# A change to a kernel

A Trainium2 kernel in raw Bass for eight cores. Each change is traced through the code before it is run; then its result is given, and at the end why.

## The inputs

From the reference program:

~~~python
kernel_name = 'mk_seq_preln_d1_jaxref_1024_e4e988'
~~~

The reference program's inputs, by name, type and shape, before any split over the cores:

~~~text
L0_attn_x: float32 [8, 2048, 1024]
L0_attn_Wq: float32 [1024, 1024]
L0_attn_bq: float32 [1024]
L0_attn_Wk: float32 [1024, 1024]
L0_attn_bk: float32 [1024]
L0_attn_Wv: float32 [1024, 1024]
L0_attn_bv: float32 [1024]
L0_attn_Wo: float32 [1024, 1024]
L0_attn_bo: float32 [1024]
L0_attn_g1: float32 [1024]
L0_attn_be1: float32 [1024]
L0_attn_W1: float32 [1024, 4096]
L0_attn_b1: float32 [4096]
L0_attn_W2: float32 [4096, 1024]
L0_attn_b2: float32 [1024]
L0_attn_g2: float32 [1024]
L0_attn_be2: float32 [1024]
L0_ffn_fast_b: float32 [16, 16]
L0_ffn_w_fc: float32 [4096, 1024]
L0_ffn_w_proj: float32 [1024, 4096]
L0_ffn_u: float32 [4096, 16]
L0_ffn_v: float32 [16, 1024]
L0_ffn_gate: float32 []
~~~

## The kernel

This version passes the check below. Parts that the changes do not touch are left out, as marked.

~~~python
import contextlib
import numpy as np
import concourse.bass as bass
import concourse.mybir as mybir
from concourse.bass_utils import run_bass_kernel_spmd
F32 = mybir.dt.float32
BF16 = mybir.dt.bfloat16
AF = mybir.ActivationFunctionType
ALU = mybir.AluOpType
AX = mybir.AxisListType
S, D, FF, NH, HD = 2048, 1024, 4096, 16, 64
ND, NF, NT = D // 128, FF // 128, S // 128
# ... lines 13 to 18 left out
BLOCKS = ["A11", "A12", "N22", "S1", "S3", "S2", "S4"]
PLACE = {"A11": 0, "S1": 1, "S3": 2, "A12": 3, "S2": 4, "S4": 5, "N22": 6}
NB = len(BLOCKS)
STEPS = {"W1": NF, "FC": NF, "W2": 16, "PJ": 8}
SLOTS = {"W1": 2 * NF, "FC": NF, "W2": 16, "PJ": 8}
STAGES = []
for _kind, _g in [("W1", 0), ("W2", 0), ("W1", 1), ("W2", 1), ("FC", 0), ("PJ", 0),
                  ("W1", 2), ("W2", 2), ("FC", 1), ("PJ", 1), ("W1", 3), ("W2", 3),
                  ("FC", 2), ("PJ", 2), ("FC", 3), ("PJ", 3)]:
    if _kind in ("W1", "FC"):
        STAGES.append((_kind, _g, 0, STEPS[_kind]))
    else:
        for _h in range(2):
            STAGES.append((_kind, _g, _h, STEPS[_kind]))
RING0 = [sum(SLOTS[st[0]] for st in STAGES[:k]) for k in range(len(STAGES) + 1)]
STEP0 = [sum(st[3] for st in STAGES[:k]) for k in range(len(STAGES) + 1)]
MAIN0 = [NF * sum(1 for st in STAGES[:k] if st[0] in ("W1", "FC")) for k in range(len(STAGES) + 1)]
HALF0 = [4 * sum(1 for st in STAGES[:k] if st[0] in ("W2", "PJ")) for k in range(len(STAGES) + 1)]
def stage_of(kind, g, h=0):
    return next(k for k, st in enumerate(STAGES) if st[:3] == (kind, g, h))
# ... lines 39 to 55 stand in the diff
    if k + 1 >= len(STAGES) or STAGES[k + 1][0] not in ("W1", "FC"):
        return []
    steps = (7, 9, 11, 13) if STAGES[k][0] == "W2" else (3, 4, 5, 6)
    return [4 * steps.index(i) + n for n in range(4)] if i in steps else []
def pair0(k):
    return MAIN0[k] // 2
def fc_pairs(k, m):
# ... lines 63 to 68 stand in the diff
    def __init__(self, eng, sem):
        self.eng, self.sem, self.n = eng, sem, 0
    def after(self, ins):
        ins.then_inc(self.sem, 1)
        self.n += 1
        self.eng.wait_ge(self.sem, self.n)
# ... lines 75 to 78 left out
    def need(self, n):
        self.eng.wait_ge(self.sem, n)
def build_program():
    nc = bass.Bass("TRN2", target_bir_lowering=False)
    def ext(name, shape):
        return nc.dram_tensor(name, shape, F32, kind="ExternalInput").ap()
# ... lines 85 to 98 left out
    w1s_d = nc.dram_tensor("w1s", [NF // 2, 128, NB, 1024], BF16).ap()
    w2s_d = nc.dram_tensor("w2s", [2, NF // 2, 128, 2, 2, 512], BF16).ap()
    fcs_d = nc.dram_tensor("fcs", [NF // 2, 128, 2, 2048], BF16).ap()
    pjs_d = nc.dram_tensor("pjs", [2, NF // 4, 128, 4, 4, 128], BF16).ap()
    a_d = nc.dram_tensor("a_res", [S, D], F32).ap()
    x1_d = nc.dram_tensor("x1_res", [S, D], F32).ap()
# ... lines 105 to 107 left out
    with contextlib.ExitStack() as ctx:
        en = ctx.enter_context
        def sem(name):
            return en(nc.semaphore(name))
        T_t = en(nc.sbuf_tensor("T", [128, 16384], F32))
        H_t = en(nc.sbuf_tensor("H", [128, 16384], F32))
        R_t = en(nc.sbuf_tensor("R", [128, 19456], F32))
# ... lines 115 to 117 left out
        b1c = en(nc.sbuf_tensor("b1c_s", [128, NF], F32))
        vfb = en(nc.sbuf_tensor("vfb", [128, ND * 32], BF16))
        fbt = en(nc.sbuf_tensor("fbt_s", [16, 16], F32))
        col = en(nc.sbuf_tensor("col", [128, 336], F32))
# ... lines 122 to 127 left out
        bn6, mv, nmu = col[:, 248:260], col[:, 260:262], col[:, 262:263]
# ... lines 129 to 131 left out
        bnh = col[:, 274:298]
# ... lines 133 to 139 left out
        def bank(b):
            return ps[:, b * 512:(b + 1) * 512]
        def bankb(b):
            return psb[:, b * 1024:(b + 1) * 1024]
        def R(o, n=1024):
            return R_t[:, o:o + n]
        def Rb(o, n=1024):
            return R_t[:, o:o + n].bitcast(BF16)
# ... lines 148 to 152 left out
        WST = [R(8192), R(9216)]
# ... lines 154 to 157 left out
        WB = dict(A11=WST[0][:, 0:512], A12=WST[0][:, 512:1024], A21=WST[1][:, 0:512],
                  N22=WST[1][:, 512:1024], S1=WST[1][:, 512:1024], S3=WST[1][:, 0:512],
                  S2=WST[0][:, 0:512], S4=WST[0][:, 512:1024])
# ... lines 161 to 163 left out
        Qb, BQ, KVT = R(12288), R(17408), R(14336)
        PJST = [R(15360, 512), R(15872, 512)]
        Wo = H_t[:, 0:8192]
        M_h, M_l = Hb[:, 16384:24576], Hb[:, 24576:32768]
        XO = [R(14336), R(12288)]
        PO = [R(16384), R(17408)]
        QN = R(9216)
        BO, G1, BE1 = (H_t[:, 4096 + 1024 * j:5120 + 1024 * j] for j in range(3))
        RINGb = [Rb(1024 * j) for j in range(NR)]
        G2, BE2, B2, SCROW = R(4096), R(5120), R(6144), R(7168)
        UT, UST = Rb(17920, 256), Rb(17664, 192)
# ... lines 175 to 181 stand in the diff
        PJ2 = [R(12288), R(18432)]
        PH0 = [R(8192 + 512 * t, 512) for t in range(4)]
        PH1 = [R(10240 + 512 * t, 512) for t in range(4)]
        ZH = [Rb(8192 + 512 * t, 512) for t in range(4)]
        ZL = [Rb(10240 + 512 * t, 512) for t in range(4)]
        X2 = [R(12288), R(18432)]
        ZT = R(13312)
# ... lines 189 to 195 stand in the diff
            return w[:, k * 1024:(k + 1) * 1024]
        def token_block(k, name, l, c):
            g = STAGES[k][1]
# ... lines 199 to 201 left out
                return T4[:, l, c + up, g * GS + hf:g * GS + hf + 256]
            cg = comb_group(k)
            n = ("T2", "T3", "T4").index(name)
# ... lines 205 to 210 stand in the diff
        pw_in = [sem(f"pw_in{j}") for j in range(4)]
        pw_hi, pw_split = sem("pw_hi"), sem("pw_split")
        w1_in, b_hi, b_split, b_sum = ([sem("w1_in0"), sem("w1_in1")], sem("b_hi"),
# ... lines 214 to 227 left out
        q_hi, q_lo, bq_in, bq_ok = sem("q_hi"), sem("q_lo"), sem("bq_in"), sem("bq_ok")
# ... lines 229 to 236 left out
        pe_step, tmp_ok, hp, half_ev = sem("pe_step"), sem("tmp_ok"), sem("hp"), sem("half_ev")
        pe_part, part_ok, sum_ok, comb_ok = (sem("pe_part"), sem("part_ok"), sem("sum_ok"),
                                             sem("comb_ok"))
        fc_comb, fc_part = sem("fc_comb"), sem("fc_part")
        frow_in, u_in, scr_out, scr_in, spj_ok = (sem("frow_in"), sem("u_in"), sem("scr_out"),
                                                  sem("scr_in"), sem("spj_ok"))
        fs_in, fc_abs, fc_tern, fc_tr, fc_ot = ([sem("fs_in0"), sem("fs_in1")], sem("fc_abs"),
                                                sem("fc_tern"), sem("fc_tr"), sem("fc_ot"))
        fcs_out = [sem("fcs_out0"), sem("fcs_out1")]
# ... lines 246 to 248 left out
        us_ok, u_tr, u_ev, ut_out = sem("us_ok"), sem("u_tr"), sem("u_ev"), sem("ut_out")
# ... lines 250 to 252 left out
        l_xb, l_v1, l_rs1, l_x1, l_v2, l_rs2, l_z, l_zh, l_zl = (
            sem("l_xb"), sem("l_v1"), sem("l_rs1"), sem("l_x1"), sem("l_v2"), sem("l_rs2"),
            sem("l_z"), sem("l_zh"), sem("l_zl"))
        t2_mm, t2_ok, y_tile = sem("t2_mm"), sem("t2_ok"), sem("y_tile")
        dve_own, act_own, pool_own = sem("dve_own"), sem("act_own"), sem("pool_own")
        def wait_tile(eng, j):
            eng.wait_ge(td[j % 2], sum(16 if m < NT else 32 for m in range(2 - j % 2, j + 1, 2)))
        def wait_z1(eng, g):
            wait_tile(eng, NT + 4 * g + 2)
            wait_tile(eng, NT + 4 * g + 3)
        def wait_all_blocks(eng):
            for b in range(3):
                eng.wait_ge(b_out[b], 16 * len(range(b, NB * NT, 3)))
# ... lines 266 to 271 stand in the diff
                PIECES += [(kind, g, h, t) for t in range(4)]
        def y_stores_before(q, b):
            return sum(1 for j in range(q) if j % 3 == b and PIECES[j][0] == "PJ")
        def prog_sync(sy):
# ... lines 276 to 358 left out
            for s in range(NT):
                next_w2(2 * s)
                next_w2(2 * s + 1)
                if s == 12:
                    sy.wait_ge(m_mm, 2 * ND)
                    for nm, dst in (("bo", BO), ("g1", G1), ("be1", BE1)):
                        sy.dma_start(out=dst, in_=row(nm)).then_inc(orow_in, 16)
# ... lines 366 to 372 left out
            def load_ring(n):
                kind, h, i = ring_src[n]
                b = n % NR
                if kind == "W1":
                    m, e = i // 4, i % 4
                    nb = 2 if e < 3 else 1
                    src = w1s_d[m, :, 2 * e:2 * e + nb].rearrange("p b f -> p (b f)")
                    dst = RINGb[b][:, 0:1024 * nb]
                elif kind == "W2":
                    src, dst = w2s_d[h, i].rearrange("p a l c -> p (a l c)"), RINGb[b]
                elif kind == "FC":
                    w = 2048 if i % 2 else 1792
                    src, dst = fcs_d[i // 2, :, i % 2, 0:w], RINGb[b][:, 0:w]
                else:
                    src, dst = pjs_d[h, i].rearrange("p j a c -> p (j a c)"), RINGb[b]
                sy.dma_start(out=dst, in_=src).then_inc(ring_in[b], 16)
            sy.wait_ge(kq_mm, 4 * NT)
            sy.wait_ge(ws_split, NF)
# ... lines 391 to 404 left out
            def load_fc(i):
                if i >= 2:
                    sy.wait_ge(fc_tern, i - 1)
# ... lines 408 to 416 stand in the diff
                j, q = m // 4, m % 4
                sy.dma_start(out=PJ2[m % 2],
# ... lines 419 to 428 left out
            for k, (kind, g, h, ns) in enumerate(STAGES):
                if k == 1:
                    sy.wait_ge(pe_step, RING0[1])
# ... lines 432 to 437 left out
                if k == 2:
                    sy.wait_ge(scr_out, 16)
                    sy.dma_start(out=SCROW, in_=scr_d.unsqueeze(0).partition_broadcast(128)
                                 ).then_inc(scr_in, 16)
                for i in range(ns):
                    per = SLOTS[kind] // ns
                    for n in range(RING0[k] + per * i, RING0[k] + per * (i + 1)):
                        if n + NR < RING0[-1]:
                            nk = ring_src[n + NR][0]
# ... lines 447 to 454 stand in the diff
                                    sy.wait_ge(pjs_out[b], 16 * 16)
                            sy.wait_ge(pe_step, n + 1)
                            load_ring(n + NR)
                    m = fc_slab(k, i)
                    if m is not None:
                        if m == 0:
                            sy.wait_ge(tr_lo, 2 * NT + 1)
# ... lines 462 to 468 stand in the diff
                        sy.wait_ge(fc_abs, 2 * NF)
                        for c in range(4):
                            sy.dma_start(out=UF[:, c].rearrange("p (i r) -> p i r", r=16),
                                         in_=u_d.rearrange("(i p) r -> i p r", p=128)
                                         [8 * c:8 * c + 8].transpose([1, 0, 2])).then_inc(u_in, 16)
                    m = pj_slab(k, i)
                    if m is not None:
                        if m == 0:
                            sy.wait_ge(l_z, 4)
# ... lines 478 to 482 left out
                            load_pj(m + 2)
                        if m:
# ... lines 485 to 498 stand in the diff
                        if i % 4 == 3:
                            qd = i // 4
                            sy.wait_ge(u_ev, qd + 1)
                            sy.dma_start(out=fcs_d[2 * qd:2 * qd + 2, :, 0, 1536:1792]
# ... lines 503 to 505 left out
        def prog_pe(t):
            def transposes(j, src, b_hi=4, b_lo=5):
                hi, lo = src
# ... lines 509 to 636 left out
            def main_half(k, i):
                kind, g, h, ns = STAGES[k]
                m, M = i // 2, pair0(k) + i // 2
                b0, b1 = 4 * (k % 2) + 2 * (m % 2), 4 * (k % 2) + 2 * (m % 2) + 1
                X, Y = bank(b0)[:, 0:256], bank(b0)[:, 256:512]
                W, Z = bank(b1)[:, 0:256], bank(b1)[:, 256:512]
# ... lines 643 to 713 left out
            for k, (kind, g, h, ns) in enumerate(STAGES):
# ... lines 715 to 717 left out
                for i in range(ns):
# ... lines 719 to 722 left out
                    else:
                        t.wait_ge(ring_in[n % NR], 16 * (n // NR + 1))
                        per = 2 if kind == "W2" else 4
                        for e in range(per):
                            hi_i = i * per + e
                            if h == 0:
                                t.wait_ge(hp, MAIN0[k - 1] + 2 * (hi_i // 2) + 2)
                            for tt in range(4):
                                if hi_i == 0:
                                    if h == 1:
                                        if tt == 0:
                                            t.wait_ge(sum_ok, MAIN0[k])
                                        if tt == 2 and k == 2:
                                            t.wait_ge(fc_ot, FC_BEFORE[2])
                                        if tt == 2 and k == PJ_STAGE + 1:
                                            t.wait_ge(pj_ot, 16)
                                    elif k == 1:
                                        if tt == 0:
                                            t.wait_ge(sum_ok, 2 * pair0(1))
                                            t.wait_ge(te_hi, 2 * NT + 1)
                                            t.wait_ge(te_lo, 2 * NT + 1)
                                        if tt == 2:
                                            t.wait_ge(fc_ot, FC_BEFORE[1])
                                    elif k >= 3:
                                        t.wait_ge(half_ev, HALF0[k - 2] + tt + 1)
# ... lines 748 to 753 left out
                                if kind == "W2":
                                    wh = slot[:, e * 1024:e * 1024 + 512]
                                    wl = slot[:, e * 1024 + 512:e * 1024 + 1024]
                                    t.matmul(bank(b), hh, wh, start=st_, stop=False)
                                    t.matmul(bank(b), hl, wh, start=False, stop=False)
                                    ins = t.matmul(bank(b), hh, wl, start=False, stop=sp_)
                                else:
                                    wh = slot.rearrange("p (j a c) -> p a j c", j=4, a=4)[:, e]
                                    t.matmul(bank(b), hh, wh, start=st_, stop=False)
                                    ins = t.matmul(bank(b), hl, wh, start=False, stop=sp_)
                        ins.then_inc(pe_step, 1)
                    if k == 0 and i in (2, 4):
                        s = NT - 2 + i // 2 - 1
# ... lines 767 to 773 stand in the diff
                            t.wait_ge(fc_ot, m - 1)
                        if m == FC_BEFORE[1]:
                            t.wait_ge(sum_ok, MAIN0[1])
                        if m == FC_BEFORE[2]:
                            t.wait_ge(half_ev, 2)
                        for c in range(ND):
                            ins = t.transpose(bankb(fc_bank(m))[:, c * 128:(c + 1) * 128],
# ... lines 781 to 784 left out
                    if m0 is not None:
                        for m in [m0 - 1] * (i > 0) + [m0] * (i == 15):
# ... lines 787 to 789 left out
                            if m == 0:
                                t.wait_ge(sum_ok, MAIN0[PJ_STAGE])
# ... lines 792 to 798 left out
                    if k == 3 and i % 4 == 2:
                        qd = i // 4
                        t.wait_ge(us_ok, qd + 1)
# ... lines 802 to 834 left out
        def prog_act(a):
# ... lines 836 to 854 left out
            def blocks_hi(s, j0, j1):
                for j in range(j0, j1):
                    n = NB * s + j
                    nm = BLOCKS[j]
                    if j < 3:
                        a.wait_ge(w1_in[j // 2], 16 * (s + 1))
                    else:
                        a.wait_ge(b_sum, 4 * s + j - 2)
                    if n >= 3:
                        a.wait_ge(b_out[n % 3], 16 * (n // 3))
                    else:
                        a.wait_ge(pw_split, 2 * ND)
                    a.activation(BOUT[n % 3][:, 0:512], WB[nm], AF.Identity,
                                 scale=-1.0 if nm == "N22" else 1.0).then_inc(b_hi, 1)
# ... lines 869 to 872 left out
            def w2_hi(n):
# ... lines 874 to 879 left out
                a.copy(WOUT[n % 2][:, 0:1024], WST2[n % 2]).then_inc(ws_hi, 1)
            def norm_heads(k):
                a.wait_ge(kq_ss, k + 1)
                st.after(a.activation(lnss, ss, AF.Ln))
                a.activation(rn, lnss, AF.Exp, scale=-0.5).then_inc(kq_rn, 1)
# ... lines 885 to 888 left out
            a.dma_start(out=b1c[:], in_=b1_d).then_inc(par_in, 16)
# ... lines 890 to 892 left out
            a.copy(ident_b[:], ident[:]).then_inc(idb_ok, 1)
# ... lines 894 to 903 left out
            a.wait_ge(par_in, 16 * 4)
            for s in range(NT):
# ... lines 906 to 917 stand in the diff
            def pj_abs(m):
                a.wait_ge(ps_in[m % 2], 16 * (m // 2 + 1))
                a.activation(PJST[m % 2], PJST[m % 2], AF.Abs, accum_out=pj_sum[:, m:m + 1]
                             ).then_inc(ps_abs, 1)
            for s in range(NT):
# ... lines 923 to 925 left out
                a.activation(Eb, Qb, AF.Exp, bias=negone).then_inc(kq_exp, 1)
# ... lines 927 to 929 left out
                a.activation(Eb, Qb, AF.Square, bias=negone).then_inc(kq_sq, 1)
# ... lines 931 to 946 left out
                a.copy(QHL[s % 2][:, 0:1024], QN).then_inc(q_hi, 1)
            for s in range(NT):
# ... lines 949 to 953 left out
                a.copy(QHL[s % 2][:, 0:1024], PO[s % 2]).then_inc(a_hi, 1)
                pj_abs(4 * s + 2)
                pj_abs(4 * s + 3)
            def fc_scale(i):
# ... lines 958 to 962 left out
                for c in range(2):
                    if c:
                        a.wait_ge(fc_abs, 2 * i + 1)
                    a.activation(JUNK, FST[i % 2][:, c * 512:(c + 1) * 512], AF.Abs,
# ... lines 967 to 993 stand in the diff
            def parts_1_5(k, m):
                M = pair0(k) + m
                if STAGES[k][0] == "W1":
# ... lines 997 to 1020 stand in the diff
                for i in range(ns):
                    if kind in ("W1", "FC"):
                        m = i // 2
                        if i % 2 == 0:
                            if k == 0 and m == 0:
# ... lines 1026 to 1031 stand in the diff
                            part_7(k, m)
                            if m:
                                function(k, 2 * m - 2)
                        elif i == ns - 1:
                            function(k, i)
                            function(k, i - 1)
                    if k == 0 and i in (2, 4):
                        s = NT - 2 + i // 2 - 1
# ... lines 1040 to 1047 stand in the diff
                            pj_out(m)
                    if k == 3 and i % 4 == 2:
                        qd = i // 4
                        a.wait_ge(u_tr, qd + 1)
# ... lines 1052 to 1061 stand in the diff
                v.wait_ge(tr_hi, j + 1)
                v.tensor_copy(T4[:, 0, :, s * 128:(s + 1) * 128],
                              bankb(b).rearrange("p (c t) -> p c t", c=ND)).then_inc(te_hi, 1)
            def z_stats(s):
                v.wait_ge(x_in, 16 * (s + 1))
                v.bn_stats(bn6[:, 0:6], XS[:, 0:512])
                st.after(v.bn_stats(bn6[:, 6:12], XS[:, 512:1024]))
                st.after(v.bn_aggr(mv, bn6.rearrange("p (a b) -> p a b", a=2)))
                v.tensor_scalar(nmu, mv[:, 0:1], -1.0, None, ALU.mult)
                v.tensor_scalar(veps, mv[:, 1:2], EPS_OUT, None, ALU.add).then_inc(z_var, 1)
# ... lines 1072 to 1080 left out
            def block_lo(s, j):
                n, nm = NB * s + j, BLOCKS[j]
                v.wait_ge(b_hi, n + 1)
                v.scalar_tensor_tensor(BOUT[n % 3][:, 512:1024], WB[nm],
                                       -1.0 if nm == "N22" else 1.0, BOUT[n % 3][:, 0:512],
                                       ALU.mult, ALU.subtract).then_inc(b_split, 1)
            def block_sums(s):
                v.wait_ge(b_split, NB * s + 3)
                v.wait_ge(w1_in[1], 16 * (s + 1))
                v.tensor_tensor(WB["S1"], WB["A21"], WB["N22"], ALU.add).then_inc(b_sum, 1)
                v.wait_ge(b_sum, 4 * s + 1)
                v.tensor_tensor(WB["S3"], WB["A11"], WB["A21"], ALU.subtract).then_inc(b_sum, 1)
                v.wait_ge(b_sum, 4 * s + 2)
                v.tensor_tensor(WB["S2"], WB["S1"], WB["A11"], ALU.subtract).then_inc(b_sum, 1)
                v.wait_ge(b_sum, 4 * s + 3)
                v.tensor_tensor(WB["S4"], WB["A12"], WB["S2"], ALU.subtract).then_inc(b_sum, 1)
            def wq_low(s):
                v.wait_ge(wq_hi, s + 1)
                c = slice((s % 2) * 512, (s % 2 + 1) * 512)
                v.tensor_tensor(wslab(wq_l, s // 2)[:, c], WQST, wslab(wq_h, s // 2)[:, c],
                                ALU.subtract).then_inc(wq_split, 1)
# ... lines 1102 to 1105 left out
            def elu_u(k, buf):
                v.wait_ge(kq_exp, k + 1)
                v.scalar_tensor_tensor(buf, Eb, 1.0, buf, ALU.min, ALU.max).then_inc(kq_u, 1)
# ... lines 1109 to 1112 left out
            def elu_n(k, dst, buf):
                v.wait_ge(kq_rn, k + 1)
                v.scalar_tensor_tensor(dst.rearrange("p (h d) -> p h d", d=HD),
                                       buf.rearrange("p (h d) -> p h d", d=HD), -1.0,
                                       rn.unsqueeze(2).broadcast_to([128, NH, HD]),
                                       ALU.add, ALU.mult).then_inc(kq_n, 1)
# ... lines 1119 to 1142 left out
            for s in range(NT):
                if s:
                    v.wait_ge(kv_mm, s)
                for j in range(2):
                    cols = slice(j * 512, (j + 1) * 512)
                    v.wait_ge(v_mm, 2 * s + j + 1)
                    v.tensor_tensor(Vb[:, cols], bank(j), BV[:, cols], ALU.add).then_inc(v_ev, 1)
                for j in range(3):
                    block_lo(s, j)
                block_sums(s)
                if s + 2 < NT:
                    z_stats(s + 2)
                for j in range(2):
                    cols = slice(j * 512, (j + 1) * 512)
# ... lines 1157 to 1171 stand in the diff
                                ).then_inc(q_lo, 1)
            v.wait_ge(bq_in, 16)
            st.after(v.tensor_scalar(BQ, BQ, 1.0, None, ALU.add))
            for s in range(NT):
                v.wait_ge(kq_n, NT + s)
                for j in range(2):
                    cols = slice(j * 512, (j + 1) * 512)
                    v.wait_ge(kq_mm, 2 * NT + 2 * s + j + 1)
                    v.tensor_tensor(Qb[:, cols], bank(2 * (s % 2) + j), BQ[:, cols], ALU.add
# ... lines 1181 to 1187 left out
                if s == 2:
                    v.wait_ge(kvt_ok, 1)
                    for p in range(ND):
                        src = bank(6 + p // 4)[:, (p % 4) * 128:(p % 4 + 1) * 128]
# ... lines 1192 to 1209 left out
                if s:
                    v.wait_ge(q_lo, s)
                else:
                    v.wait_ge(b_split, NB * NT)
# ... lines 1214 to 1250 left out
            for s in range(NT):
                P = PO[s % 2]
# ... lines 1253 to 1256 left out
                for j in range(2):
# ... lines 1258 to 1263 left out
                    last = v.bn_stats(bn6[:, 6 * j:6 * j + 6], P[:, cols])
                st.after(last)
                st.after(v.bn_aggr(mv, bn6.rearrange("p (a b) -> p a b", a=2)))
                v.tensor_scalar(veps, mv[:, 1:2], EPS_IN, None, ALU.add).then_inc(a_var, 1)
# ... lines 1268 to 1272 left out
                v.scalar_tensor_tensor(P, P, rs, BE1, ALU.mult, ALU.add).then_inc(a_ok, 1)
# ... lines 1274 to 1291 left out
            def ternary(w, sc, dst, done, run=1024):
# ... lines 1293 to 1299 left out
                v.scalar_tensor_tensor(dst, w, nthr, gt, ALU.is_lt, ALU.subtract).then_inc(done, 1)
            def fc_ternary(i):
                v.wait_ge(fc_abs, 2 * (i + 1))
                sc = sc_fc[:, i:i + 1]
                st.after(v.tensor_tensor(fadd, fsum[:, 0:1], fsum[:, 1:2], ALU.add))
# ... lines 1305 to 1308 left out
                    wait_all_slabs(v)
                    v.wait_ge(a_out[1], 16 * (NT // 2))
# ... lines 1311 to 1318 stand in the diff
                v.tensor_tensor(S4, A12, S2, ALU.subtract).then_inc(fc_comb, 1)
            def add_parts(k, m):
                kind = STAGES[k][0]
                M = pair0(k) + m
                b0, b1 = 4 * (k % 2) + 2 * (m % 2), 4 * (k % 2) + 2 * (m % 2) + 1
                X, Y = bank(b0)[:, 0:256], bank(b0)[:, 256:512]
                W, Z = bank(b1)[:, 0:256], bank(b1)[:, 256:512]
                CA, CB = TMP[0], TMP[1]
                n = RING0[k] + (4 if kind == "W1" else 2) * m
# ... lines 1328 to 1346 stand in the diff
                v.wait_ge(pj_in[m % 2], 16 * (m // 2 + 1))
                if m:
# ... lines 1349 to 1351 left out
                elif m == 0:
                    v.wait_ge(pe_step, RING0[PJ_STAGE])
# ... lines 1354 to 1356 left out
            def w2_half(k, t):
                kind, g, h, ns = STAGES[k]
                q = HALF0[k] + t
                dst = (PH0 if h == 0 else PH1)[t]
                v.wait_ge(pe_step, RING0[k] + ns)
                v.wait_ge(pc_in[q % 3], 16 * (q // 3 + 1))
                if g:
                    wait_tile(v, NT + 4 * (g - 1) + t)
                v.tensor_tensor(dst, bank(4 * (k % 2) + t), PIECE[q % 3], ALU.add
# ... lines 1366 to 1372 stand in the diff
                if k == len(STAGES) - 1:
                    v.wait_ge(y_tile, t + 1)
                else:
                    v.wait_ge(pe_step, RING0[k] + ns)
                tmp = ZT[:, (t % 2) * 512:(t % 2) * 512 + 512]
                st.after(v.tensor_tensor(tmp, bank(4 * (k % 2) + t),
                                         SCROW[:, h * 512:(h + 1) * 512], ALU.mult))
# ... lines 1380 to 1390 stand in the diff
                    v.tensor_scalar(veps, mv[:, 1:2], EPS_IN, None, ALU.add).then_inc(l_v1, 1)
                elif part == 1:
                    v.scalar_tensor_tensor(PH0[t], PH0[t], mv[:, 0:1], G2[:, 0:512],
                                           ALU.subtract, ALU.mult)
                    st.after(v.scalar_tensor_tensor(PH1[t], PH1[t], mv[:, 0:1], G2[:, 512:1024],
                                                    ALU.subtract, ALU.mult))
                elif part == 2:
                    v.wait_ge(l_rs1, lt + 1)
                    v.wait_ge(l_xb, lt + 1)
                    v.scalar_tensor_tensor(X[:, 0:512], PH0[t], rs, X[:, 0:512],
                                           ALU.mult, ALU.add).then_inc(l_x1, 1)
                    v.scalar_tensor_tensor(X[:, 512:1024], PH1[t], rs, X[:, 512:1024],
                                           ALU.mult, ALU.add).then_inc(l_x1, 1)
                    v.wait_ge(l_x1, 2 * lt + 2)
                    v.bn_stats(bn6[:, 0:6], X[:, 0:512])
                    st.after(v.bn_stats(bn6[:, 6:12], X[:, 512:1024]))
                    st.after(v.bn_aggr(mv2, bn6.rearrange("p (a b) -> p a b", a=2)))
                    v.tensor_scalar(veps, mv2[:, 1:2], EPS_OUT, None, ALU.add).then_inc(l_v2, 1)
                elif part == 4:
                    v.wait_ge(l_rs2, lt + 1)
                    if lt:
                        v.wait_ge(l_zh, lt)
                    v.tensor_scalar(ZT, X, mv2[:, 0:1], rs, ALU.subtract, ALU.mult
                                    ).then_inc(l_z, 1)
                elif part == 6:
                    v.wait_ge(l_zh, lt + 1)
                    v.wait_ge(l_z, lt + 1)
                    v.tensor_tensor(ZL[t], ZT, ZH[t], ALU.subtract).then_inc(l_zl, 1)
            def u_stack(qd):
# ... lines 1420 to 1436 left out
                v.tensor_tensor(lo, ug.unsqueeze(2).broadcast_to([128, 4, 2, 16]),
                                hi[:, :, 0:2, :], ALU.subtract).then_inc(us_ok, 1)
            for k, (kind, g, h, ns) in enumerate(STAGES):
                other = 4 * ((k + 1) % 2)
                if kind in ("W2", "PJ") and h == 1:
# ... lines 1442 to 1448 stand in the diff
                            pj_half(k - 1, tt)
                for i in range(ns):
                    if k == 0 and i in (2, 4):
                        s = NT - 2 + i // 2 - 1
# ... lines 1453 to 1473 stand in the diff
                            u_stack(i // 4)
                    if k in T2_STAGE and i == t2_slot(kind):
                        v.wait_ge(t2_mm, T2_STAGE[k] + 1)
                        tb = bank(other)[0:32, :]
                        if pj_slab(k, i) is not None:
# ... lines 1479 to 1499 left out
                    if parts and parts[0] == 0:
                        if STAGES[k + 1][0] == "FC":
                            wait_z1(v, STAGES[k + 1][1])
                        else:
                            v.wait_ge(te_lo, 2 * NT + 1)
                        v.wait_ge(pe_step, RING0[k])
                    if parts and k in T2_STAGE and i >= t2_slot(kind):
                        v.wait_ge(t2_ok, T2_STAGE[k] + 1)
                    if parts and k <= 2:
                        v.wait_ge(fc_tern, sum(1 for at in FC_STEPS if at <= (k, i)))
# ... lines 1510 to 1517 left out
        def prog_pool(gp):
# ... lines 1519 to 1535 left out
            def load_piece(q):
# ... lines 1537 to 1542 left out
                lt = 4 * g + t
                rows = slice(lt * 128, (lt + 1) * 128)
                if kind == "W2":
                    src = a_d
                else:
                    src = x1_d
# ... lines 1549 to 1551 left out
            def store_y(q):
                kind, g, h, t = PIECES[q]
                lt = 4 * g + t
# ... lines 1555 to 1578 left out
            for k, (kind, g, h, ns) in enumerate(STAGES):
# ... lines 1580 to 1591 left out
                if k in LN_STAGE:
                    for t in range(4):
                        lt = 4 * LN_STAGE[k] + t
# ... lines 1595 to 1655 left out
~~~

## The check

Each version is built for the chip and then run in the instruction-level simulator with its race detector on. The run must end, and the outputs must be finite and agree with the reference within bounds. A version can fail by a data race, a semaphore race, a deadlock, NaN or inf, wrong values, a read of memory that it has not written, or a refusal by the build. The simulator fills memory that was never written with NaN and refuses most reads of bytes that still belong to an earlier tile. The race detector takes semaphore waits and drains, with what follows from them, as order. Queue order serves between TensorE's matmuls and transposes, except in the row-tile case below; on another engine it does not order a compute instruction's write after an earlier compute instruction's read, whatever the distance. It also counts as data races, when nothing orders them, two engines on one PSUM bank and 32-partition quadrant, reads included; two matmuls from different row tiles of one tiling mode into one bank and quadrant; and two Pool instructions in which different Q7 cores both read or both write the same 16 partitions, the cores being counted from each operand's start partition. A wait on an engine's compute instruction covers its earlier compute instructions. Most reads of SBUF or PSUM bytes last written under another tensor's name are refused, padding included.

## Change 1, to the kernel above

~~~diff
--- before.py
+++ after.py
@@ -39,17 +39,25 @@
 LN_STAGE = {stage_of("W2", g, 1) + 1: g for g in range(G)}
 T2_STAGE = {k + 2: g for k, g in LN_STAGE.items()}
 YEV_STAGE = {stage_of("PJ", g, 1) + 1: g for g in range(G)}
-FC_STEPS = ([(0, i) for i in range(6, 32, 2)] + [(1, i) for i in (0, 1, 3, 4, 6, 7, 9, 10, 12, 13)]
-            + [(2, i) for i in (0, 1, 2, 4, 5, 7, 8, 10, 12)])
-FC_BEFORE = [sum(1 for st in FC_STEPS if st[0] < k) for k in range(4)]
+FC_STEPS = ([(0, i) for i in (5, 8, 11, 14, 17, 20, 23, 26, 28, 30)]
+            + [(1, i) for i in range(16) if i not in (3, 7, 11)]
+            + [(2, i) for i in (0, 1, 2, 3, 4, 5, 6, 8, 10)])
 FC_AT = {STEP0[k] + i: m for m, (k, i) in enumerate(FC_STEPS)}
 def fc_slab(k, i, later=0):
     return FC_AT.get(STEP0[k] + i - later)
+def fc_stage(m):
+    n = STEP0[FC_STEPS[m][0]] + FC_STEPS[m][1] + 2
+    return max(k for k in range(3) if STEP0[k] <= n)
+FC_BEFORE = [sum(1 for m in range(NF) if fc_stage(m) < k) for k in range(4)]
+def fc_buf(p):
+    return p % 2 if p < 8 else 0
+def fc_stored(p, b):
+    return 32 * sum(1 for j in range(p) if fc_buf(j) == b)
 PJ_STAGE = stage_of("W2", 1, 0)
 def pj_slab(k, i):
     return 16 * (k - PJ_STAGE) + i if k in (PJ_STAGE, PJ_STAGE + 1) else None
 def fc_bank(m):
-    return (6, 2, 4)[FC_STEPS[m][0]] + m % 2
+    return (6, 2, 4)[fc_stage(m)] + m % 2
 def pj_bank(m):
     return (6 if m < 16 else 2) + m % 2
 def comb_parts(k, i):
@@ -63,6 +71,22 @@
     return m + NF // 2 * sum(1 for st in STAGES[:k] if st[0] == "FC")
 def comb_group(k):
     return None if k == 0 else 1 if STAGES[k][:2] == ("FC", 0) else 0
+def ln_parts(k, i):
+    if k in LN_STAGE:
+        return [i] if STAGES[k][0] == "W1" else list(range((3 * i + 3) // 4, (3 * i + 6) // 4))
+    if k - 1 in LN_STAGE and STAGES[k][0] == "PJ":
+        return [24 + i]
+    return []
+def ln_group(k):
+    return LN_STAGE[k] if k in LN_STAGE else LN_STAGE[k - 1]
+def z1_group(k):
+    return LN_STAGE[k - 1] if k - 1 in LN_STAGE else LN_STAGE[k - 2]
+def z1_tiles(k, i):
+    if k - 1 in LN_STAGE and (i < 3 or (i == 3 and STAGES[k - 1][0] == "W1")):
+        return [i]
+    if k - 2 in LN_STAGE and STAGES[k - 2][0] == "FC" and i == 0:
+        return [3]
+    return []
 def t2_slot(kind):
     return 5 if kind == "W2" else 2
 class Steps:
@@ -175,7 +199,7 @@
         UF = T_t[:].rearrange("p (l c t) -> p l c t", l=2, c=ND)[:, 0, 4:8, 128:256]
         FST = [R(12288), R(18432)]
         TERN = [Rb(10240, 512), Rb(10752, 512)]
-        OA, OB = Rb(13312, 768), Rb(11264)
+        OA, OB = [Rb(13312, 768), Rb(8192, 768)], [Rb(11264), Rb(9216)]
         OUTT = [Rb(13312, 512), Rb(13824, 512)]
         TERN2 = [T4[:, m, 4:8, GS + 256:2 * GS] for m in range(2)]
         GT, FE = Rb(17664, 512), R(17664, 512)
@@ -189,7 +213,7 @@
         PIECE = [R(14336, 512), R(14848, 512), R(16384, 512)]
         TMP = [R(15360, 512), R(15872, 512)]
         RTMP = R(16896, 512)
-        PT15, PT1, PT5, PT7 = R(16896, 512), R(16896, 256), R(17152, 256), R(18176, 256)
+        PT7 = R(18176, 256)
         T2 = Rb(17408, 256)
         JUNK = Rb(17408, 256)
         def wslab(w, k):
@@ -205,6 +229,16 @@
             if cg is None:
                 return Rb(4096 + 1024 * n).rearrange("p (l c t) -> p l c t", l=2, c=4)[:, l, c]
             return T4[:, l, c + (0, 0, 4)[n], cg * GS + (0, 256, 0)[n]:cg * GS + (256, 512, 256)[n]]
+        def part_buf(k, m):
+            if m % 2 == 0:
+                return R(16896, 512).rearrange("p (a b) -> p a b", b=128)
+            cg = comb_group(k)
+            if cg is None:
+                return SCROW[:, 0:512].rearrange("p (a b) -> p a b", b=128)
+            return T_t[:].rearrange("p (l c t) -> p l c t", l=2, c=ND)[
+                :, 1, 4:8, cg * 256 + 128:cg * 256 + 256]
+        def halves(x):
+            return x.rearrange("p (a b) -> p a b", b=128)
         def h_pair(i, hl):
             return Hb[:, i * 1024 + hl * 512:i * 1024 + hl * 512 + 512]
         id_in, par_in, x_in, bias_in = sem("id_in"), sem("par_in"), sem("x_in"), sem("bias_in")
@@ -266,6 +300,9 @@
         def wait_all_slabs(eng):
             for b in range(2):
                 eng.wait_ge(wo_out[b], 32 * (NF // 2))
+        def wait_fcs(eng):
+            for b in range(2):
+                eng.wait_ge(fcs_out[b], fc_stored(NF // 2, b))
         PIECES = []
         for k, (kind, g, h, _) in enumerate(STAGES):
             if kind in ("W2", "PJ"):
@@ -408,9 +445,10 @@
                 sy.dma_start(out=FST[i % 2], in_=wfc_d[i * 128:(i + 1) * 128, :]
                              ).then_inc(fs_in[i % 2], 16)
             def store_fc(m):
+                b = fc_buf(m)
                 sy.wait_ge(fc_comb, m + 1)
-                sy.dma_start(out=fcs_d[m, :, 0, 0:1536], in_=OA).then_inc(fcs_out[0], 16)
-                sy.dma_start(out=fcs_d[m, :, 1], in_=OB).then_inc(fcs_out[1], 16)
+                sy.dma_start(out=fcs_d[m, :, 0, 0:1536], in_=OA[b]).then_inc(fcs_out[b], 16)
+                sy.dma_start(out=fcs_d[m, :, 1], in_=OB[b]).then_inc(fcs_out[b], 16)
             def load_pj(m):
                 if m >= 2:
                     sy.wait_ge(pj_tern, m - 1)
@@ -447,8 +485,7 @@
                             if nk == "W2" and n + NR == RING0[1]:
                                 wait_all_slabs(sy)
                             if nk == "FC" and n + NR == RING0[stage_of("FC", 0)]:
-                                for b in range(2):
-                                    sy.wait_ge(fcs_out[b], 16 * NF // 2)
+                                wait_fcs(sy)
                                 sy.wait_ge(ut_out, 16 * 8)
                             if nk == "PJ" and n + NR == RING0[stage_of("PJ", 0)]:
                                 for b in range(2):
@@ -462,7 +499,7 @@
                             load_fc(1)
                         elif m + 1 < NF:
                             load_fc(m + 1)
-                    m = fc_slab(k, i, 3)
+                    m = fc_slab(k, i, 4)
                     if m is not None and m % 2:
                         store_fc(m // 2)
                     if k == 2 and i == 15:
@@ -485,14 +522,16 @@
                             store_pj(m - 1)
                     if k == PJ_STAGE + 2 and i == 0:
                         store_pj(31)
-                    if k - 1 in LN_STAGE and i < 4:
-                        lt = 4 * LN_STAGE[k - 1] + i
+                    for t in z1_tiles(k, i):
+                        lt = 4 * z1_group(k) + t
                         j = NT + lt
-                        sy.wait_ge(pe_step, RING0[k])
-                        sy.wait_ge(us_ok, 8)
+                        if t == 0:
+                            sy.wait_ge(pe_step, RING0[k])
+                            sy.wait_ge(sum_ok, MAIN0[k])
+                            sy.wait_ge(us_ok, 8)
                         wait_tile(sy, j - 2)
                         sy.wait_ge(l_zl, lt + 1)
-                        for l, z in enumerate((ZH[lt % 4], ZL[lt % 4])):
+                        for l, z in enumerate((ZH[t], ZL[t])):
                             sy.dma_start(out=T4[:, l, :, lt * 128:(lt + 1) * 128], in_=z,
                                          transpose=True).then_inc(td[j % 2], 16)
                     if k == 3:
@@ -767,7 +806,7 @@
                         t.wait_ge(a_hi, s + 1)
                         t.wait_ge(a_lo, s + 1)
                         transposes(NT + 1 + s, both(QHL[s % 2]))
-                    m = fc_slab(k, i - 1) if i else None
+                    m = fc_slab(k, i, 2)
                     if m is not None:
                         t.wait_ge(fc_tern, m + 1)
                         if m >= 2:
@@ -906,12 +945,13 @@
                 blocks_hi(s, 0, 3)
                 if s + 2 < NT:
                     z_affine(s + 2)
-                blocks_hi(s, 3, NB)
+                blocks_hi(s, 3, 6)
                 a.wait_ge(kq_ev, 2 * (s + 1))
                 if s == 0:
                     a.wait_ge(vfb_ok, 1)
                 a.activation(Eb, Kb, AF.Exp, bias=negone).then_inc(kq_exp, 1)
                 wq_high(s)
+                blocks_hi(s, 6, NB)
                 a.wait_ge(kq_u, s + 1)
                 a.activation(Eb, Kb, AF.Square, bias=negone).then_inc(kq_sq, 1)
                 norm_heads(s)
@@ -967,27 +1007,27 @@
                                  accum_out=fsum[:, c:c + 1]).then_inc(fc_abs, 1)
             def fc_out(i):
                 a.wait_ge(fc_tr, i + 1)
-                src = bankb(fc_bank(i))
+                src, p = bankb(fc_bank(i)), i // 2
+                oa, ob = OA[fc_buf(p)], OB[fc_buf(p)]
                 if i % 2 == 0:
-                    if i >= 2:
-                        for b in range(2):
-                            a.wait_ge(fcs_out[b], 16 * (i // 2))
+                    if fc_stored(p, fc_buf(p)):
+                        a.wait_ge(fcs_out[fc_buf(p)], fc_stored(p, fc_buf(p)))
                     else:
                         wait_all_slabs(a)
-                    a.copy(OA[:, 0:512], src[:, 0:512]).then_inc(fc_part, 1)
-                    a.wait_ge(fc_part, i // 2 + 1)
-                    a.copy(OB[:, 0:512], src[:, 512:1024]).then_inc(fc_ot, 1)
-                else:
-                    st.after(a.copy(OA[:, 512:1024], src[:, 0:512]))
-                    a.activation(OB[:, 1536:2048], src[:, 512:1024], AF.Identity, scale=-1.0
+                        a.wait_ge(q_lo, NT)
+                    a.copy(oa[:, 0:512], src[:, 0:512]).then_inc(fc_part, 1)
+                    a.wait_ge(fc_part, p + 1)
+                    a.copy(ob[:, 0:512], src[:, 512:1024]).then_inc(fc_ot, 1)
+                else:
+                    st.after(a.copy(oa[:, 512:1024], src[:, 0:512]))
+                    a.activation(ob[:, 1536:2048], src[:, 512:1024], AF.Identity, scale=-1.0
                                  ).then_inc(fc_ot, 1)
             def pj_out(m):
                 a.wait_ge(pj_tr, m + 1)
                 if m >= 2:
                     a.wait_ge(pjs_out[m % 2], 16 * (m // 2))
                 elif m == 0:
-                    for b in range(2):
-                        a.wait_ge(fcs_out[b], 16 * NF // 2)
+                    wait_fcs(a)
                     a.wait_ge(l_zh, 4)
                     a.wait_ge(l_zl, 4)
                 a.copy(OUTT[m % 2], bankb(pj_bank(m))).then_inc(pj_ot, 1)
@@ -997,24 +1037,29 @@
                     a.wait_ge(pe_step, RING0[k] + 4 * m + 1)
                 else:
                     a.wait_ge(pe_part, 2 * fc_pairs(k, m) + 1)
+                if M >= 2:
+                    a.wait_ge(sum_ok, 2 * (M - 1))
+                a.copy(part_buf(k, m), halves(bank(4 * (k % 2) + 2 * (m % 2)))
+                       ).then_inc(part_ok, 1)
+            def part_7(k, m):
+                M = pair0(k) + m
+                if STAGES[k][0] == "W1":
+                    a.wait_ge(pe_step, RING0[k] + 4 * m + 2)
+                else:
+                    a.wait_ge(pe_part, 2 * fc_pairs(k, m) + 2)
                 if M:
                     a.wait_ge(sum_ok, 2 * M)
-                a.copy(PT15, bank(4 * (k % 2) + 2 * (m % 2))).then_inc(part_ok, 1)
-            def part_7(k, m):
-                if STAGES[k][0] == "W1":
-                    a.wait_ge(pe_step, RING0[k] + 4 * m + 2)
-                else:
-                    a.wait_ge(pe_part, 2 * fc_pairs(k, m) + 2)
                 a.copy(PT7, bank(4 * (k % 2) + 2 * (m % 2) + 1)[:, 256:512]).then_inc(part_ok, 1)
             def function(k, i):
                 w = MAIN0[k] + (i ^ 1)
                 a.wait_ge(sum_ok, w + 1)
                 buf = TMP[i % 2]
                 if STAGES[k][0] == "W1":
-                    a.activation(buf, buf, AF.Gelu, bias=b1c[:, i:i + 1]).then_inc(tmp_ok, 1)
+                    st.after(a.activation(buf, buf, AF.Gelu, bias=b1c[:, i:i + 1]))
                 else:
                     st.after(a.activation(buf, buf, AF.Relu, scale=scn_fc[:, i:i + 1]))
-                    a.activation(buf, buf, AF.Square).then_inc(tmp_ok, 1)
+                    st.after(a.activation(buf, buf, AF.Square))
+                a.copy(h_pair(i, 0), buf).then_inc(tmp_ok, 1)
             a.preload_act_table_set("gelu_and_others")
             for k, (kind, g, h, ns) in enumerate(STAGES):
                 base, other = 4 * (k % 2), 4 * ((k + 1) % 2)
@@ -1026,6 +1071,7 @@
                                 a.wait_ge(a_out[0], 16 * (NT // 2))
                                 a.wait_ge(a_out[1], 16 * (NT // 2))
                                 a.wait_ge(a_lo, NT)
+                                a.wait_ge(comb_ok, 16)
                             parts_1_5(k, m)
                             if m:
                                 function(k, 2 * m - 1)
@@ -1040,8 +1086,8 @@
                         t_lo(NT + 1 + s, s)
                     if fc_slab(k, i) is not None:
                         fc_scale(fc_slab(k, i))
-                    if fc_slab(k, i, 1) is not None:
-                        fc_out(fc_slab(k, i, 1))
+                    if fc_slab(k, i, 2) is not None:
+                        fc_out(fc_slab(k, i, 2))
                     m0 = pj_slab(k, i)
                     if m0 is not None:
                         for m in [m0 - 1] * (i > 0) + [m0] * (i == 15):
@@ -1052,10 +1098,11 @@
                         if qd:
                             a.wait_ge(ut_out, 16 * qd)
                         a.copy(UT[0:96, :], bankb(0)[0:96, 0:512]).then_inc(u_ev, 1)
-                    if k in LN_STAGE and i % 8 == 5:
-                        lt = 4 * LN_STAGE[k] + i // 8
-                        a.wait_ge(l_z, lt + 1)
-                        a.copy(ZH[i // 8], ZT).then_inc(l_zh, 1)
+                    for n in ln_parts(k, i):
+                        if n % 8 == 5:
+                            lt = 4 * ln_group(k) + n // 8
+                            a.wait_ge(l_z, lt + 1)
+                            a.copy(ZH[n // 8], ZT).then_inc(l_zh, 1)
         def prog_dve(v):
             st = Steps(v, dve_own)
             def t_hi(j, s, b=4):
@@ -1157,15 +1204,16 @@
                     if j == 1:
                         if s + 2 < NT:
                             z_low(s + 2)
-                        for jb in range(3, NB):
+                        for jb in range(3, 6):
                             block_lo(s, jb)
                     v.wait_ge(kq_mm, 2 * s + j + 1)
                     v.tensor_tensor(Kb[:, cols], bank(2 + j), BK[:, cols], ALU.add
                                     ).then_inc(kq_ev, 1)
                 elu_u(s, Kb)
-                wq_low(s)
                 elu_ss(s)
                 elu_n(s, Kb, Kb)
+                wq_low(s)
+                block_lo(s, 6)
             def q_low(s):
                 v.wait_ge(q_hi, s + 1)
                 v.tensor_tensor(QHL[s % 2][:, 1024:2048], QN, QHL[s % 2][:, 0:1024], ALU.subtract
@@ -1311,8 +1359,8 @@
                 ternary(FST[i % 2], sc, TERN[i % 2], fc_tern)
             def fc_sums(m):
                 v.wait_ge(fc_ot, 2 * m + 2)
-                A11, A21, S1 = OA[:, 0:512], OA[:, 512:1024], OA[:, 1024:1536]
-                A12, S2, S4, N22 = (OB[:, 512 * j:512 * j + 512] for j in range(4))
+                A11, A21, S1 = (OA[fc_buf(m)][:, 512 * j:512 * j + 512] for j in range(3))
+                A12, S2, S4, N22 = (OB[fc_buf(m)][:, 512 * j:512 * j + 512] for j in range(4))
                 st.after(v.tensor_tensor(S1, A21, N22, ALU.subtract))
                 st.mark(v.tensor_tensor(A21, A11, A21, ALU.subtract))
                 st.after(v.tensor_tensor(S2, S1, A11, ALU.subtract))
@@ -1328,19 +1376,20 @@
                 if M:
                     v.wait_ge(hp, 2 * M)
                 v.wait_ge(part_ok, 2 * M + 2)
-                st.after(v.tensor_tensor(PT7, PT7, PT5, ALU.add))
+                pt = part_buf(k, m)
+                P1, P5, P7 = pt[:, 0:2], pt[:, 2:4], halves(PT7)
+                st.after(v.tensor_tensor(P7, P7, P5, ALU.add))
                 v.wait_ge(pe_step, n + (3 if kind == "W1" else 2))
-                st.after(v.tensor_copy(PT5, X))
-                v.tensor_tensor(CB[:, 256:512], PT7, PT5, ALU.add)
-                v.tensor_tensor(CA[:, 256:512], Y, PT5, ALU.add)
+                st.after(v.tensor_copy(P5, halves(X)))
+                v.tensor_tensor(halves(CB[:, 256:512]), P7, P5, ALU.add)
+                v.tensor_tensor(halves(CA[:, 256:512]), halves(Y), P5, ALU.add)
                 if kind == "W1":
                     v.wait_ge(pe_step, n + 4)
-                v.tensor_tensor(CB[:, 0:256], Z, PT5, ALU.add).then_inc(sum_ok, 1)
-                v.tensor_tensor(CA[:, 0:256], W, PT1, ALU.add).then_inc(sum_ok, 1)
+                v.tensor_tensor(halves(CB[:, 0:256]), halves(Z), P5, ALU.add).then_inc(sum_ok, 1)
+                v.tensor_tensor(halves(CA[:, 0:256]), halves(W), P1, ALU.add).then_inc(sum_ok, 1)
             def split_h(k, i):
                 w = MAIN0[k] + (i ^ 1)
                 v.wait_ge(tmp_ok, w + 1)
-                st.after(v.tensor_copy(h_pair(i, 0), TMP[i % 2]))
                 v.tensor_tensor(h_pair(i, 1), TMP[i % 2], h_pair(i, 0), ALU.subtract
                                 ).then_inc(hp, 1)
             def pj_ternary(m):
@@ -1366,7 +1415,8 @@
                                 ).then_inc(half_ev, 1)
                 v.wait_ge(half_ev, q + 1)
                 st.after(v.tensor_tensor(dst, dst, B2[:, h * 512:(h + 1) * 512], ALU.add))
-                return v.bn_stats(bnh[:, 6 * t:6 * t + 6] if h == 0 else bn6[:, 6:12], dst)
+                if h == 0:
+                    st.after(v.bn_stats(bnh[:, 6 * t:6 * t + 6], dst))
             def pj_half(k, t):
                 kind, g, h, ns = STAGES[k]
                 q = HALF0[k] + t
@@ -1380,11 +1430,11 @@
                 v.wait_ge(pc_in[q % 3], 16 * (q // 3 + 1))
                 v.tensor_tensor(PIECE[q % 3], tmp, PIECE[q % 3], ALU.add).then_inc(half_ev, 1)
             def ln_step(k, i):
-                g, t, part = LN_STAGE[k], i // 8, i % 8
+                g, t, part = ln_group(k), i // 8, i % 8
                 lt = 4 * g + t
                 X = X2[t % 2]
                 if part == 0:
-                    last = w2_half(k - 1, t)
+                    last = v.bn_stats(bn6[:, 6:12], PH1[t])
                     cp = st.mark(v.tensor_copy(bn6[:, 0:6], bnh[:, 6 * t:6 * t + 6]))
                     st.after(last)
                     st.after(v.bn_aggr(mv, bn6.rearrange("p (a b) -> p a b", a=2)))
@@ -1442,7 +1492,8 @@
                     for tt in range(4):
                         if kind == "W2":
                             v.wait_ge(frow_in, 48)
-                            st.after(w2_half(k - 1, tt))
+                            v.wait_ge(fcs_out[1], fc_stored(NF // 2, 1))
+                            w2_half(k - 1, tt)
                         else:
                             if tt == 0 and k == stage_of("PJ", 0, 1):
                                 v.wait_ge(scr_in, 16)
@@ -1453,21 +1504,23 @@
                         t_hi(NT + 1 + s, s)
                     if fc_slab(k, i) is not None:
                         fc_ternary(fc_slab(k, i))
-                    m = fc_slab(k, i, 2)
+                    m = fc_slab(k, i, 3)
                     if m is not None and m % 2:
                         fc_sums(m // 2)
                     if pj_slab(k, i) is not None:
                         pj_ternary(pj_slab(k, i))
                     if k in YEV_STAGE and i in (0, 2, 4, 6):
                         pj_half(k - 1, i // 2)
-                    if k in LN_STAGE:
+                    if k in LN_STAGE or ln_parts(k, i):
                         if k == 3 and i == 0:
-                            for b in range(2):
-                                v.wait_ge(fcs_out[b], 16 * NF // 2)
+                            wait_fcs(v)
                         if k == PJ_STAGE + 2 and i == 0:
                             for b in range(2):
                                 v.wait_ge(pjs_out[b], 16 * 16)
-                        ln_step(k, i)
+                        if k in LN_STAGE and i % 8 == 0:
+                            w2_half(k - 1, i // 8)
+                        for n in ln_parts(k, i):
+                            ln_step(k, n)
                         if k == 3 and i == 0:
                             v.memset(UT[96:128, :], 0.0)
                         if k == 3 and i % 4 == 1:
~~~

### Trace

1. The hunks in order.
 - Constants: new `FC_STEPS` (10 + 13 + 9 slabs), `fc_stage`, `FC_BEFORE`, `fc_buf`, `fc_stored`, `fc_bank`; new `ln_parts`, `ln_group`, `z1_group`, `z1_tiles`.
 - Buffers: `OA`/`OB` become pairs (new parts at R 8192 and 9216); `PT15, PT1, PT5` give way to `part_buf`, which alternates R 16896 with SCROW or T space.
 - `wait_fcs`: both `fcs_out` semaphores at `fc_stored(16, b)`.
 - Sync: `store_fc` picks a buffer and moves from 3 to 4 steps after its slab; z1 transposes follow `z1_tiles`, with a new `sum_ok` wait.
 - PE: slab transposes 2 steps after the slab (was 1).
 - ACT: `blocks_hi` split at 6; `fc_out` buffered and 2 steps later; `parts_1_5`, `part_7`, `function` changed, the last now writing `h_pair(i, 0)`; ZH copies by `ln_parts`.
 - DVE: `block_lo` 6 moved; `fc_sums` buffered and 3 steps later; `add_parts` views; `split_h` without its copy; `w2_half` and `ln_step` regrouped, with a wait on `fcs_out[1]`.

2. Slab numbers. `STEP0` is 0, 32, 48, 64 for k = 0..3. Stage 0 holds m = 0..9. Stage 1 takes i = 0,1,2,4,5,6,8,9,10,12,13,14,15, which gives m = 10..22: m=15 at (1,6), m=17 at (1,9), m=18 at (1,10), m=19 at (1,12), m=20 at (1,13), m=21 at (1,14). Stage 2 holds m = 23..31, the last at (2,10). The total is 32 = NF.

3. `fc_stage` adds 2 steps. m=8 is at 28+2=30, stage 0; m=9 at 32, stage 1. m=20 is at 45+2=47, stage 1; m=21 at 48, stage 2. Hence `FC_BEFORE` = [0, 9, 21, 32]. The banks are 6/7 in stage 0, 2/3 in stage 1, 4/5 in stage 2. Slab 9 takes bank 3 at (1,0), after `t.wait_ge(sum_ok, MAIN0[1])`, which is 32 and covers stage 0's reads. Slab 21 takes bank 5 after `half_ev` 2, so banks 4 and 5 are evacuated. The bank ownership is consistent.

4. Does the new half of the buffers clash with PH0? `OA[1]` is R 8192..8960 and `OB[1]` R 9216..10240, both inside PH0 (8192..10240). Pairs 1, 3, 5, 7 use them; pair 7 is slabs 14 and 15. DVE at k=2 waits `fcs_out[1]` at 4*32 = 128 before `w2_half` writes PH0. Slab 15 is stored at (1,10). The earlier QN tenant is covered by `a.wait_ge(q_lo, NT)`. That overlap closes on those waits.

5. `fcs_out` as a semaphore: a pair adds 16 + 16 to one semaphore, and the next `fc_out` on that buffer waits for the full `fc_stored(p, b)` before writing. Two pairs of one buffer are therefore never in flight together, and no wait asks for a partial count. The Trainium skill's DMA page says that only the full increment means all data landed; these waits ask for exactly that.

6. Part buffers: `halves(bank)` is [128,4,128], so `pt[:, 0:2]` is the old PT1 and `pt[:, 2:4]` the old PT5. For odd m ≥ 3, `parts_1_5` waits `sum_ok` 2*(M-1), which covers the sums of M-2, the last user of that buffer. `part_7` now waits `sum_ok` 2*M before overwriting PT7. SCROW is loaded only at k == 2, and the k=0 use is finished when `sum_ok` reaches 32, which PE needs before stage 1. No gap shows.

7. `function` writes the high half after `st.after`, and `tmp_ok` comes on the copy; `split_h` waits `tmp_ok` and reads both. The rounding is the same, and `hp` still comes last. ACT's added `h_pair` write reuses space that the preceding stages read; for k=0 nothing in the ring stages has read it yet.

8. The single-buffered tail, p ≥ 8. Does ACT's wait for a store ever depend on itself? `fc_out(18)` (p=9) runs on ACT at (1,12) and needs `fc_stored(9,0)` = 5*32 = 160, so pair 8's store. Slab 17 has sums at (1,12) and its store on sync at (1,13). Sync first waits for PE to finish step (1,13). PE's transposes at (1,12) are slab 18 and want `fc_ot` 17 (slabs 0..16), already met; at (1,13) no slab is due (linear 43 is not in `FC_AT`). Sync also waits `fc_tern` 20 through `load_fc(21)`; `fc_scale(19)` precedes `fc_out(18)` on ACT, so DVE can deliver it. This one closes.

9. The same for p=10. `fc_out(20)` runs on ACT at linear 45+2 = 47, that is (1,15). The buffer is 0, and `fc_stored(10,0)` counts j = 0,2,4,6,8,9: 6*32 = 192. ACT waits `fcs_out[0] >= 192`, hence for pair 9's store, before it can give slab 20's `fc_ot`.

10. Where is pair 9 stored? Slab 19 is at (1,12), linear 44; `fc_slab(k, i, 4)` meets it at linear 48, that is (2,0). Its sums come at (1,15) on DVE, which is free to run them. On sync, step (2,0) first walks the ring loop: n = RING0[2] = 64 + 16 = 80, and n + NR is far below the end, so `sy.wait_ge(pe_step, n + 1)` asks for 81 before `store_fc(9)` stands in the queue. Value 81 is the increment at the end of PE's step (2,0).

11. Can PE finish step (2,0)? Stage 2 is W2 with h = 1, and at hi_i == 0 it has `if tt == 2 and k == 2: t.wait_ge(fc_ot, FC_BEFORE[2])`. That constant is now 21, so PE needs `fc_out(20)`. The increment `ins.then_inc(pe_step, 1)` follows this wait in PE's order.

12. The chain: PE at (2,0) waits `fc_ot` 21 from ACT's `fc_out(20)`; ACT waits `fcs_out[0]` 192 from sync's `store_fc(9)`; sync waits `pe_step` 81 from PE at (2,0). Could another path raise one of them? `fcs_out[0]` is raised only by `store_fc`, and the 192nd unit only by pair 9; `fc_ot` comes only from `fc_out`, in order; pe_step 81 is PE's own. Nothing breaks the ring, on any schedule.

13. Checked against the version before: slab 22 was at (1,13), put out at (1,14), and waited for slab 21's pair, stored 3 steps after (1,12), at (1,15). Of PE that sync step needs only step (1,15), which lies before the `fc_ot` wait of stage 2. The old order had no cycle; the longer lags push pair 9's store across the stage boundary.

14. Remaining places: `z1_tiles` and `ln_parts` act from k=3 on, after this point. The moved `block_lo`/`blocks_hi` of j = 6 keep their `b_hi`/`b_split` order on both engines, and N22's WB space (WST[1] upper) is overwritten by S1 only on paper, since `block_sums` runs under the passing order of waits.

15. Weighing: the buffer, bank and semaphore counts close in the printed lines, while the cycle among PE, ACT and sync at (2,0) is certain. The run is forecast to stop there, with instructions waiting for ever.

Verdict before the run: it deadlocks (chance of passing: 4 in 100).

### Result

The version deadlocked.

~~~text
DeadlockException: Deadlock detected!
simulate(): machine quiescent with 5 timeline(s) still parked — deadlock:
  Core 0: ACT waits for SP, SP waits for PE, PE waits for ACT.
  Core 0: ACT is stuck at I-24492 (EventSemaphore, just before kernel.py:1018): fcs_out0 (Sem203) is 160 and must be >= 192. SP I-984 (DMACopy, kernel.py:450) would add 16, but comes 5 instructions after I-979, where SP is stuck; 13 more instructions would add to it.
  Core 0: SP is stuck at I-979 (EventSemaphore, just before kernel.py:425): pe_step (Sem182) is 80 and must be >= 81. PE I-8490 (Matmult, kernel.py:798) would add 1, but comes 18 instructions after I-8472, where PE is stuck; 491 more instructions would add to it.
  Core 0: PE is stuck at I-8472 (EventSemaphore, just before kernel.py:796): fc_ot (Sem202) is 20 and must be >= 21. ACT I-24495 (TensorCopy, kernel.py:1020) would add 1, but comes 3 instructions after I-24492, where ACT is stuck; 11 more instructions would add to it.
  Core 0: DVE is stuck at I-28965 (EventSemaphore, just before kernel.py:1352): fc_abs (Sem199) is 46 and must be >= 48. ACT I-24498 (Activation, kernel.py:1006) would add 1, but comes 6 instructions after I-24492, where ACT is stuck; 17 more instructions would add to it.
  Core 0: PL is stuck at I-33166 (EventSemaphore, just before kernel.py:1615): fc_tern (Sem200) is 23 and must be >= 32. DVE I-28975 (TensorScalarPtr, kernel.py:1348) would add 1, but comes 10 instructions after I-28965, where DVE is stuck; 8 more instructions would add to it.
~~~

## Trying a fix

Steps 9 to 12 found it: ACT needs fcs_out0 192 (is 160), which SP's store_fc(9) supplies behind pe_step 81, while PE needs fc_ot 21. The skip of 11 in FC_STEPS sets slab 19 too late. Pair 9 must be stored within stage 1.

~~~diff
--- before.py
+++ after.py
@@ -41,5 +41,5 @@
 YEV_STAGE = {stage_of("PJ", g, 1) + 1: g for g in range(G)}
 FC_STEPS = ([(0, i) for i in (5, 8, 11, 14, 17, 20, 23, 26, 28, 30)]
-            + [(1, i) for i in range(16) if i not in (3, 7, 11)]
+            + [(1, i) for i in range(16) if i not in (3, 7, 12)]
             + [(2, i) for i in (0, 1, 2, 3, 4, 5, 6, 8, 10)])
 FC_AT = {STEP0[k] + i: m for m, (k, i) in enumerate(FC_STEPS)}
~~~

Slab 19 moves to (1,11), so its sums come at (1,14) and store_fc(9) at (1,15), behind pe_step 80 only; fc_out(20) then passes. The slab count, FC_BEFORE and banks stay. Later pairs also close: pair 10 is stored at (2,2), where PE needs no later output. The denser run up to (1,11) has precedents. A race in the new part buffers, or in stages not yet reached, is the main remaining risk. Chance of passing: 77 in 100.

The patched version failed with a data race.

~~~text
RaceCondition: Single-core race (core 0)
WRITE(R) without proper synchronization with prior op READ(R) which is DVE instruction #1876, but this WRITE is only synchronized with DVE instructions through #1875.
Prior Instruction I-30518 : DVE TensorTensor out=[dt.bfloat16@R_set+23552:[[38912, 128], [1, 1024]]] in=[dt.float32@R_set+13312:[[19456, 128], [1, 1024]], dt.bfloat16@R_set+19456:[[38912, 128], [1, 1024]]] op=AluOpType.subtract  update:S[l_zl]++1
Current Instruction I-30521 : DVE TensorTensor out=[dt.float32@R_set+13312:[[19456, 128], [1, 512]]] in=[dt.float32@ps_set+2048:[[4096, 128], [1, 512]], dt.float32@R_set+7168:[[19456, 128], [1, 512]]] op=AluOpType.mult  update:S[dve_own]++1
~~~

### A second try, on top of the first

The deadlock is gone, and a race that it hid now shows. I-30518 is part 6 of `ln_step`: it reads ZT at R 13312, writes ZL[3] (bf16 offset 23552, so R 11776) and raises `l_zl`. I-30521 is `pj_half` writing `tmp`, the first half of ZT, from bank 0 and SCROW at R 7168. The change's `ln_parts` moves parts 24 to 31 into the PJ stage of h = 0. Part 6 of tile 3 is then n = 30 in its last steps, and the next stage opens with `pj_half(k - 1, 0)`. No wait of DVE on itself covers #1876, and queue order does not serve. DVE has to wait for `l_zl` before ZT is rewritten. A wait inside part 6 covers all three FC groups and also the next tile's part 4.

~~~diff
--- before.py
+++ after.py
@@ -1467,4 +1467,5 @@
                     v.wait_ge(l_z, lt + 1)
                     v.tensor_tensor(ZL[t], ZT, ZH[t], ALU.subtract).then_inc(l_zl, 1)
+                    v.wait_ge(l_zl, lt + 1)
             def u_stack(qd):
                 UF4 = UF.rearrange("p c (i r) -> p c i r", r=16)
~~~

Only part 6 raises `l_zl`, once a tile in order, so lt + 1 is the exact count and DVE waits for its own issued instruction: no cycle can arise. ACT's read of ZT is already covered by `l_zh`. PE, sync and Pool see no new condition. What remains is a further race or wait past the second PJ stage, chiefly in z1 tile 3 or the part buffers in T, whose left-out lines cannot be weighed. Chance of passing: 80 in 100.

The patched version passed the check.

The run confirms that both faults are cured in the check; the patched version was not run on a chip. The wait is needed for tile 3 of the FC groups; elsewhere it adds some order. One wait before the first `pj_half` of each PJ stage of h = 1 would be narrower. "bank 0" is false: 2048 is bank 4. "behind pe_step 80 only" omits `fc_comb` 10 and `load_fc(23)`. "must be stored within stage 1": a store ahead of the wait for 81 would serve.

## Why change 1 failed

For the deadlock the rule is in the code: each engine's increment stands behind its own wait, so a store that frees a buffer has to be issued before its engine waits on the one held up. Before the change the last such store of stage 1 came at (1,15), ahead of PE's `fc_ot` wait in stage 2. A chip would hang too; the Trainium skill's page on debugging hangs lists unsatisfiable semaphore waits as a cause.

For the race the rule is the check's: on DVE queue order does not put a write after an earlier read. Before the change part 6 of tile 3 ran at i = 30 of the FC stage, and the whole PJ stage of h = 0 lay between it and the first `pj_half`. `ln_parts` removed that distance. Distance alone is no order. The old order likely came through PE: `pj_half` waits for `pe_step`, PE's matmuls of that stage wait for `hp`, and DVE raises the last `hp` of the FC stage after part 6. The DVE lines that place those splits are left out, so this is inferred. With part 6 moved behind them, that path no longer covers it.

The trace in hindsight. The forecast was right, and by the right cause. Steps 9 to 12 decided it: 192, 81 and 21 recount correctly and are the message's three thresholds. The message also confirms step 8's 160, since pair 8's store did land.

Step 14 is false in "N22's WB space (WST[1] upper) is overwritten by S1 only on paper". `WB` gives N22 and S1 the same `WST[1][:,512:1024]`, and `block_sums` really writes S1 there after `b_split` reaches `NB * s + 3`. The moved block, `BLOCKS[6]`, is S4, in `WST[0][:,512:1024]`, the space of A12.

Step 14 also set `z1_tiles` and `ln_parts` aside by position, and "under the passing order of waits" is an appeal, not a test. The first run settled nothing from k=3 on, as it stopped at (2,0). The second run found a fault in that unreached part: the race on `ZT` between `ln_step` part 6 and `pj_half`. No step of the trace looked there, so step 15's "the buffer, bank and semaphore counts close in the printed lines" claims more than was checked. The patched version, with a wait on `l_zl` in part 6, passed.

To carry over. When a pipeline's lags or buffer counts change, follow each buffer-free wait to the step that issues the freeing store, and check whether the issuing engine must first pass a wait on the engine that is itself held up, especially where a lag crosses a stage boundary. Where work moves into a later stage, check too that its last reads of a scratch buffer are ordered by waits or drains before the next stage writes it, even on one engine, unless both are TensorE's matmuls or transposes, where the check lets queue order serve except between different row tiles of one tiling mode in one bank and quadrant.
